# A change to a kernel

A Trainium2 kernel in raw Bass. Each change is traced through the code before it is run; then its result is given, and at the end why.

## The inputs

From the reference program:

~~~python
kernel_name = 'mk_seq_preln_d1_jaxref_r8_72e79f'
~~~

The reference program's inputs, by name, type and shape:

~~~text
L0_attn_x: float32 [2, 1024, 128]
L0_attn_W_attn: float32 [128, 384]
L0_attn_b_attn: float32 [384]
L0_attn_W_proj: float32 [128, 128]
L0_attn_b_proj: float32 [128]
L0_ffn_Wg: float32 [8, 128]
L0_ffn_W1: float32 [8, 512, 128]
L0_ffn_b1: float32 [8, 512]
L0_ffn_Wo: float32 [128, 256]
L0_ffn_bo: float32 [128]
~~~

## The kernel

This version passes the check below. Parts that the changes do not touch are left out, as marked.

~~~python
import concourse.bass as bass
from concourse import mybir
# ... lines 3 to 9 stand in the diff
AX = mybir.AxisListType
P = 128
B, T, C = 2, 1024, 128
H, DH = 16, 8
WIN, POOLED, LEVELS = 64, 8, 4
NB = T // WIN
GH = 4
NG = H // GH
UNITS = B * NG
# ... lines 19 to 30 stand in the diff
C_PADMASK = C_BAND + WIN
C_POOLW = C_PADMASK + NB * LK
C_DEN = C_POOLW + 1
C_IOTA = C_DEN + GH * DH
C_NONPAD = C_IOTA + E
C_ONES = C_NONPAD + NB * LK
C_SEL = C_ONES + P
C_HEAD = C_SEL + 2
C_COLS = C_HEAD + GH
def shape_constants(np):
# ... lines 41 to 47 stand in the diff
    weight = POOLED * 2.0 ** ((np.arange(P) % LK) // POOLED)
    c[:, C_POOLW] = weight
    for j in range(GH):
        c[j * LK:(j + 1) * LK, C_DEN + j * DH:C_DEN + (j + 1) * DH] = weight[:LK, None]
# ... lines 52 to 55 left out
    for r in range(2 * GH):
        c[SR + r, C_HEAD + r % GH] = 1.0
    return c
GENERAL = {"bias", "xT", "qk", "kp", "v", "pv", "guard", "shiftT", "proj", "w1", "w2", "x2T", "gatelog", "hidT", "y"}
ACT_LAST = {"v", "hidT"}
# ... lines 61 to 71 stand in the diff
        if k % 4 == 1 and norms:
# ... lines 73 to 122 stand in the diff
                s.append(("y", t - 1))
    return s + [("hidT", B * TT - 1), ("y", B * TT - 1)]
SCHEDULE = schedule()
GEN = [s for s in SCHEDULE if s[0] in GENERAL]
GEN_AT = {s: n for n, s in enumerate(GEN)}
GEN_BANKS = 3
SCORE_BANKS = 3
HID_BANKS = 5
P_RING = 4
# ... lines 132 to 137 stand in the diff
        def sb(name, shape, dt=F32):
            return ctx.enter_context(nc.sbuf_tensor(name, shape, dt))
        def sem(name):
# ... lines 141 to 148 stand in the diff
        bv_hi = sb("bv_hi", [2, C], F32R)
        bv_lo = sb("bv_lo", [2, C])
        xres = sb("xres", [P, B * TT, C])
        xnorm = sb("xnorm", [P, B * TT, C])
# ... lines 153 to 178 left out
        qst = [sb(f"qst{i}", [P, T], F32R) for i in range(2)]
        qmk = [sb(f"qmk{i}", [P, GH, T], F32R) for i in range(2)]
        kst = [sb(f"kst{i}", [P, PAD + T], F32R) for i in range(2)]
        pks = sb("pks", [SR, NB * LK], F32R)
        pkm = [sb(f"pkm{i}", [P, NB, GH, LK], F32R) for i in range(2)]
        vaug = [sb(f"vaug{i}", [P, NB // 2, GH, WIN]) for i in range(2)]
        work = sb("work", [P, P_RING * 512 + 2 * NB * WIN])
        prob = [work[:, i * 512:(i + 1) * 512].rearrange("p (c j q) -> p c j q", c=2, j=GH) for i in range(P_RING)]
# ... lines 187 to 194 stand in the diff
        rstd = sb("rstd", [P, TT])
        nhalf = sb("nhalf", [P, TT])
        w1_stage = [xpool[:, :, :, :].rearrange("p (t a) l k -> p t (a l k)", t=4), kpool[:, :].rearrange("p (t c) -> p t c", t=4),
                    xnorm[:, 0:4, :], xnorm[:, 4:8, :]]
# ... lines 199 to 207 left out
        x2T = [(xT_hi, xT_lo), (kst[0], kst[1])]
        glog = sb("glog", [P, TT, E])
        gtop = sb("gtop", [P, TT, 8])
        gidx = sb("gidx", [P, TT, 8], U32)
        gidx_f = sb("gidx_f", [P, TT, TOPK])
        gexp = sb("gexp", [P, TT, E])
        gsel = sb("gsel", [P, 2, TT, E])
        gsum = sb("gsum", [P, 4, TT])
        comb = sb("comb", [P, B * TT, E])
        csum = sb("csum", [P, B * TT])
# ... lines 218 to 224 left out
        def gen_bank(step):
            return bank[5 + GEN_AT[step] % GEN_BANKS]
        x_in = [sem(f"x_in{b}") for b in range(3)]
# ... lines 228 to 233 stand in the diff
        wqkv_ready = sem("wqkv_ready")
        gen_full = sem("gen_full")
        gen_hi = sem("gen_hi")
        gen_dve = sem("gen_dve")
        gen_act = sem("gen_act")
        veps_ready, rstd_ready, xn_ready, ln2_ready = sem("veps_ready"), sem("rstd_ready"), sem("xn_ready"), sem("ln2_ready")
        xb_ready = sem("xb_ready")
        pool_ready, shift_ready = sem("pool_ready"), sem("shift_ready")
        qst_in = [sem(f"qst_in{i}") for i in range(2)]
        kst_in = [sem(f"kst_in{i}") for i in range(2)]
        qmk_in = [sem(f"qmk_in{i}") for i in range(2)]
        pkm_in = [sem(f"pkm_in{i}") for i in range(2)]
        shift_in = [sem(f"shift_in{i}") for i in range(2)]
        pks_in = sem("pks_in")
        score_full, exp_done, out_done, norm_done, vaug_ready = (sem(n) for n in ("score_full", "exp_done", "out_done", "norm_done", "vaug_ready"))
        w1_fixed = sem("w1_fixed")
        gl_ready, gsub_ready, gexp_ready, comb_ready = (sem(n) for n in ("gl_ready", "gsub_ready", "gexp_ready", "comb_ready"))
        hid_full, sig_done, hid_done, acc_done = (sem(n) for n in ("hid_full", "sig_done", "hid_done", "acc_done"))
        out_sent = [sem(f"out_sent{i}") for i in range(2)]
        dve_step, pool_step = sem("dve_step"), sem("pool_step")
        def wait_gen_done(eng, step):
            kind = step[0] in ACT_LAST
            n = sum((s[0] in ACT_LAST) == kind for s in GEN[:GEN_AT[step] + 1])
            eng.wait_ge(gen_act if kind else gen_dve, n)
        def wait_gen_full(eng, step):
            eng.wait_ge(gen_full, GEN_AT[step] + 1)
        def wait_gen_hi(eng, step):
            eng.wait_ge(gen_hi, sum(s[0] in ACT_FIRST for s in GEN[:GEN_AT[step] + 1]))
# ... lines 262 to 268 stand in the diff
            xv = x_d.rearrange("b (t p) c -> b p t c", p=P)
            sp.dma_start(xres[:, 0:TT // 2, :], xv[0, :, 0:TT // 2, :]).then_inc(x_in[0], 16)
            sp.dma_start(const[:, :], const_d).then_inc(const_in, 16)
            sp.dma_start(xres[:, TT // 2:TT, :], xv[0, :, TT // 2:TT, :]).then_inc(x_in[1], 16)
            sp.dma_start(xres[:, TT:2 * TT, :], xv[1]).then_inc(x_in[2], 16)
            sp.dma_start(wproj[:, :], wproj_d).then_inc(late_in, 16)
            sp.dma_start(bproj_b[:, :], bproj_d.partition_broadcast(P)).then_inc(late_in, 16)
            sp.dma_start(bo_b[:, :], bo_d.partition_broadcast(P)).then_inc(late_in, 16)
            sp.dma_start(wo_raw[:, :], wo_d).then_inc(late_in, 16)
            sp.dma_start(wg_raw[:, :], wg_d).then_inc(late_in, 16)
            def move(dst, src):
                return sp.dma_start(dst.bitcast(F32), src.bitcast(F32))
            def load_w1(n):
                sp.dma_start(w1_stage[n % STAGES], w1_d[n].rearrange("(t p) c -> p t c", p=P)).then_inc(w1_in[n % STAGES], 16)
            def load_stacks(u):
                b, g, s = u // NG, u % NG, u % 2
                rows = slice(g * GH * DH, (g + 1) * GH * DH)
                wait_gen_done(sp, ("qk", b, 0, 1))
                if u < 2:
                    sp.wait_ge(zero_ready, 1 + u)
                else:
                    sp.wait_ge(score_full, (u - 2) * SPU + 2)
                for n, src in enumerate((q_hi, q_hi, q_lo)):
                    move(qst[s][n * 32:(n + 1) * 32, :], src[rows, :]).then_inc(qst_in[s], 16)
                if u:
                    wait_unit_loads(sp, u - 1, PKM)
                wait_gen_done(sp, ("kp", b))
                for n, src in enumerate((kpool_hi, kpool_lo, kpool_hi)):
                    move(pks[n * 32:(n + 1) * 32, :], src[rows, :]).then_inc(pks_in, 16)
                sp.wait_ge(pks_in, 48 * (u + 1))
                for j in range(GH):
                    move(pkm[s][j:SR:GH, :, j, :], pks[j:SR:GH, :].rearrange("p (c k) -> p c k", k=LK)).then_inc(pkm_in[s], 16)
            def load_local(u):
                g, s = u % NG, u % 2
                rows = slice(g * GH * DH, (g + 1) * GH * DH)
                if u >= 2:
                    sp.wait_ge(score_full, (u - 1) * SPU)
                for n, src in enumerate((k_hi, k_lo, k_hi)):
                    move(kst[s][n * 32:(n + 1) * 32, PAD:], src[rows, :]).then_inc(kst_in[s], 16)
                wait_unit_loads(sp, u, QST)
                for j in range(GH):
                    move(qmk[s][j:SR:GH, j, :], qst[s][j:SR:GH, :]).then_inc(qmk_in[s], 16)
# ... lines 311 to 339 stand in the diff
            for t in range(B * TT):
                wait_gen_done(sp, ("y", t))
                sp.dma_start(out_d[t // TT, (t % TT) * P:(t % TT + 1) * P, :], yout[t % 2][:, :]).then_inc(out_sent[t % 2], 16)
            for i in range(2):
                sp.wait_ge(out_sent[i], 16 * B * TT // 2)
        @block.gpsimd
        def _(gp):
            steps = [0]
            def then(ins):
                steps[0] += 1
# ... lines 350 to 357 stand in the diff
                gp.wait_ge(late_in, 80)
                gp.tensor_tensor(xres[:, b * TT:(b + 1) * TT, :], xres[:, b * TT:(b + 1) * TT, :],
                                 bproj_b[:, :].unsqueeze(1).broadcast_to([P, TT, C]), ALU.add).then_inc(xb_ready, 1)
            def values_of(hu):
                u, h = hu // 2, hu % 2
                b, g = u // NG, u % NG
                if hu == 0 or hu == UNITS:
                    for n in range(2):
                        wait_gen_done(gp, ("v", b, n))
                if hu >= 2:
                    gp.wait_ge(out_done, 4 * (hu - 1))
# ... lines 369 to 373 left out
            def blank_keys(i):
                then(gp.memset(pkm[i][:, :, :, :].bitcast(F32), 0.0))
                then(gp.memset(kst[i][:, 0:PAD].bitcast(F32), 0.0))
                then(gp.memset(kst[i][SR:SR + 2, :].bitcast(F32), 1.0))
                for j in range(GH):
                    then(gp.tensor_copy(pkm[i][SR:SR + 2 * GH, :, j, :],
                                        const[SR:SR + 2 * GH, C_HEAD + j:C_HEAD + j + 1].unsqueeze(2).broadcast_to([2 * GH, NB, LK])))
# ... lines 381 to 390 stand in the diff
                then(gp.memset(vaug[i][:, :, :, :], 0.0))
                for j in range(GH):
                    ins = gp.memset(vaug[i][:, :, j, 32 + j * DH:32 + (j + 1) * DH], 1.0)
# ... lines 394 to 400 left out
            n_ln = 2
            def fix_w1(n):
                st = w1_stage[n % STAGES]
                wait_gen_done(gp, ("bias",))
                gp.wait_ge(w1_in[n % STAGES], 16 * (n // STAGES + 1))
                then(gp.tensor_tensor(st[:, :, 0:C - 1], st[:, :, 0:C - 1], st[:, :, C - 1:C].broadcast_to([P, 4, C - 1]), ALU.subtract))
                gp.tensor_copy(st[:, :, C - 1:C], b1_col[:, 4 * n:4 * n + 4].unsqueeze(2)).then_inc(w1_fixed, 1)
            adds = 0
            for step in SCHEDULE:
                if step[0] == "norm":
# ... lines 411 to 429 stand in the diff
                    then(gp.memset(wg_raw[:, C - 1:C], 0.0))
                    for n in range(STAGES):
                        fix_w1(n)
                elif step[0] == "w1" and step[1] >= STAGES:
                    fix_w1(step[1])
                elif step[0] == "hidden" and step[2] > 0:
                    _, t, e = step
                    gp.wait_ge(hid_done, t * E + e + 1)
                    if e > 1:
                        gp.wait_ge(acc_done, adds)
                    adds += 1
                    gp.tensor_tensor(gacc[t % 2][:, :], gacc[t % 2][:, :], gtmp[(adds - 1) % TMP_RING][:, :], ALU.add).then_inc(acc_done, 1)
        @block.scalar
        def _(act):
# ... lines 444 to 448 left out
            for step in SCHEDULE:
                kind = step[0]
                if kind == "xT":
                    _, b, n = step
# ... lines 453 to 456 left out
                elif kind == "qk":
                    _, b, t, n = step
# ... lines 459 to 464 left out
                    act.activation(arena[:, 2 * t, 512 * n:512 * (n + 1)], gen_bank(step)[:, :], ACT.Identity,
                                   bias=bias_col[:, t:t + 1]).then_inc(gen_hi, 1)
                elif kind == "v":
                    _, b, n = step
# ... lines 469 to 480 left out
                elif kind == "x2T":
                    _, b, n = step
                    wait_gen_full(act, step)
                    act.activation(x2T[b][0][:, PAD + 512 * n:PAD + 512 * (n + 1)], gen_bank(step)[:, :], ACT.Copy).then_inc(gen_hi, 1)
                elif kind == "score":
                    _, u, i = step
                    act.wait_ge(score_full, sc + 1)
                    if i < 2:
                        if u >= 2:
                            act.wait_ge(out_done, 8 * (u - 1))
                        act.activation(probp[u % 2][:, 8 * i:8 * (i + 1), :],
                                       bank[sc % SCORE_BANKS][:, :].rearrange("p (c q) -> p c q", q=WIN), ACT.Exp).then_inc(exp_done, 1)
                    else:
                        if lo >= P_RING:
                            act.wait_ge(out_done, lo - P_RING + 1)
                        act.activation(prob[lo % P_RING][:, :, :, :],
                                       bank[sc % SCORE_BANKS][:, :].rearrange("p (c j q) -> p c j q", c=2, j=GH), ACT.Exp).then_inc(exp_done, 1)
                        lo += 1
                    sc += 1
                elif kind == "norm":
                    _, u, h = step
                    hu, rows, cols = 2 * u + h, slice(32 * (u % NG), 32 * (u % NG + 1)), slice(512 * h, 512 * (h + 1))
                    act.wait_ge(out_done, 4 * (hu + 1))
                    if u == NG and h == 0:
# ... lines 505 to 511 stand in the diff
                    act.wait_ge(hid_full, hn + 1)
                    if hn == 0:
                        act.wait_ge(out_done, 8 * UNITS)
                    if hn >= SIG_RING:
                        act.wait_ge(hid_done, hn - SIG_RING + 1)
                    act.activation(sig[hn % SIG_RING][:, :], bank[hn % HID_BANKS][:, HID:2 * HID], ACT.Sigmoid).then_inc(sig_done, 1)
# ... lines 518 to 526 left out
        def _(dve):
            steps = [0]
            def then(ins):
                steps[0] += 1
# ... lines 531 to 556 stand in the diff
                return ap.rearrange("p (g d j) -> p g d j", g=NG, j=GH)
            def weights():
                dve.memset(xT_hi[:, 0:PAD].bitcast(F32), 0.0)
# ... lines 560 to 563 left out
                dve.tensor_scalar(by_row(wqkv[:, 0:C]), by_d(wattn[:, 0:C]), QSCALE, None, ALU.mult)
                dve.tensor_copy(by_row(wqkv[:, C:2 * C]), by_d(wattn[:, C:2 * C]))
                then(dve.tensor_copy(wqkv[:, 2 * C:3 * C], wattn[:, 2 * C:3 * C]))
                then(dve.tensor_copy(wqkv_hi[:, :], wqkv[:, :]))
# ... lines 568 to 583 stand in the diff
                    bk = gen_bank(step)
                    (wait_gen_hi if kind in ACT_FIRST else wait_gen_full)(dve, step)
                if kind == "bias":
                    dve.tensor_copy(bias_col[:, :], bk[:, 0:2])
                    dve.tensor_copy(b1_col[:, :], bk[:, P:P + 4 * E]).then_inc(gen_dve, 1)
# ... lines 589 to 592 left out
                elif kind == "stat":
                    _, b, n = step
# ... lines 595 to 598 left out
                elif kind == "xT":
                    _, b, n = step
                    if b:
                        dve.wait_ge(pool_ready, b)
                    cols = slice(PAD + 512 * n, PAD + 512 * (n + 1))
# ... lines 604 to 622 left out
                elif kind == "qk":
                    _, b, t, n = step
                    cols = slice(512 * n, 512 * (n + 1))
# ... lines 626 to 635 left out
                elif kind == "pv":
# ... lines 637 to 643 left out
                    for ci in range(4):
                        src = slice(ci * LK, (ci + 1) * LK)
# ... lines 646 to 650 left out
                elif kind == "guard":
                    _, u, m = step
# ... lines 653 to 659 left out
                    dve.tensor_reduce(mx[0:WIN, :, :], sc[0:WIN, :, 0, :, 0, :], AX.X, ALU.max)
                    dve.tensor_reduce(mx[WIN:P, :, :], sc[WIN:P, :, 1, :, 0, :], AX.X, ALU.max).then_inc(gen_dve, 1)
                elif kind == "shift":
                    u = step[1]
# ... lines 664 to 681 stand in the diff
                    _, b, n = step
                    tiles = slice(b * TT + 4 * n, b * TT + 4 * n + 4)
# ... lines 684 to 693 stand in the diff
                    dve.tensor_tensor(w1T_lo[:, step[1], :], bk[:, :], w1T_hi[:, step[1], :].bitcast(F32), ALU.subtract).then_inc(gen_dve, 1)
                elif kind == "w2":
                    dve.tensor_copy(woT[:, :, :], bk[:, 0:HID].rearrange("p (a c) -> p a c", a=2))
                    then(dve.tensor_copy(wgT[:, :], bk[:, HID:HID + E]))
                    then(dve.tensor_copy(wgT_hi[:, :], wgT[:, :]))
                    dve.tensor_tensor(wgT_lo[:, :], wgT[:, :], wgT_hi[:, :].bitcast(F32), ALU.subtract).then_inc(gen_dve, 1)
                elif kind == "x2T":
                    _, b, n = step
                    cols = slice(PAD + 512 * n, PAD + 512 * (n + 1))
                    dve.tensor_tensor(x2T[b][1][:, cols], bk[:, :], x2T[b][0][:, cols].bitcast(F32), ALU.subtract).then_inc(gen_dve, 1)
# ... lines 704 to 733 stand in the diff
                    if e == 0:
                        if t >= 2:
                            wait_gen_full(dve, ("hidT", t - 2))
# ... lines 737 to 742 left out
                    dve.scalar_tensor_tensor(dst[:, :], bank[hn % HID_BANKS][:, 0:HID], comb[:, t, e:e + 1], sig[hn % SIG_RING][:, :],
                                             ALU.mult, ALU.mult).then_inc(hid_done, 1)
# ... lines 745 to 754 left out
        def _(pe):
# ... lines 756 to 761 left out
            for step in SCHEDULE:
                kind = step[0]
                if kind in GENERAL:
                    bk = gen_bank(step)
# ... lines 766 to 773 left out
                elif kind == "xT":
                    _, b, n = step
                    pe.wait_ge(xn_ready, 2 * b + n + 1)
# ... lines 777 to 780 left out
                elif kind == "qk":
                    _, b, t, n = step
                    pe.wait_ge(xt_ready, 2 * b + n + 1)
                    cols = slice(PAD + 512 * n, PAD + 512 * (n + 1))
                    ins = split3(bk[:, :], (wq, wk)[t], (xT_hi[:, cols], xT_lo[:, cols]))
                elif kind == "kp":
                    pe.wait_ge(pool_ready, step[1] + 1)
                    ins = split3(bk[:, :], wk, tuple(x[:, :, :].rearrange("p c k -> p (c k)") for x in (xpool_hi, xpool_lo)))
                elif kind == "v":
                    _, b, n = step
                    pe.wait_ge(cst_ready, 1)
                    pe.wait_ge(xt_ready, 2 * b + n + 1)
                    for i in range(4):
                        t = 4 * n + i
                        rows = slice(PAD + t * P, PAD + (t + 1) * P)
                        out = bk[:, i * C:(i + 1) * C]
                        split3(out, (xT_hi[:, rows], xT_lo[:, rows]), wv, stop=False)
                        ins = pe.matmul(out, rows2[:, NB * LK:NB * LK + P], bv2[:, :], start=False, stop=True)
                elif kind == "pv":
                    b = step[1]
                    for i in range(4):
                        out = bk[:, i * C:(i + 1) * C]
                        split3(out, tuple(x[:, 4 * i:4 * i + 4, :].rearrange("p c k -> p (c k)") for x in (xpool_hi, xpool_lo)), wv, stop=False)
                        ins = pe.matmul(out, rows2[:, 4 * i * LK:4 * (i + 1) * LK], bv2[:, :], start=False, stop=True)
                elif kind == "guard":
                    _, u, m = step
                    wait_unit_loads(pe, u, QST, PKM)
                    for i in range(2):
                        t = 2 * m + i
                        ins = pe.matmul(bk[:, i * 256:(i + 1) * 256], qst[u % 2][0:SR, t * P:(t + 1) * P],
# ... lines 811 to 820 stand in the diff
                        ins = pe.matmul(bk[:, i * C:(i + 1) * C], attT[:, t * P:(t + 1) * P], wproj[:, :], start=True, stop=True)
                elif kind == "w1":
                    pe.wait_ge(w1_fixed, step[1] + 1)
                    if step[1] == 0:
                        wait_unit_loads(pe, UNITS - 1, QST, KST)
                        wait_unit_loads(pe, UNITS - 2, QST, KST)
                    for i in range(4):
                        ins = pe.transpose(bk[:, i * P:(i + 1) * P], w1_stage[step[1] % STAGES][:, i, :], ident)
                elif kind == "w2":
                    pe.wait_ge(w1_fixed, STAGES)
# ... lines 831 to 833 left out
                elif kind == "x2T":
                    _, b, n = step
# ... lines 836 to 855 left out
                elif kind == "score":
                    _, u, i = step
                    s = u % 2
                    out = bank[sc % SCORE_BANKS]
                    if sc >= SCORE_BANKS:
                        pe.wait_ge(exp_done, sc - SCORE_BANKS + 1)
                    if i == 0:
                        wait_unit_loads(pe, u, SHIFT)
                    if i < 2:
                        for k in range(8):
                            c = 8 * i + k
                            ins = pe.matmul(out[:, k * WIN:(k + 1) * WIN], pkm[s][0:SR + 2 * GH, c, :, :].rearrange("p j k -> p (j k)"),
                                            qst[s][0:SR + 2 * GH, c * WIN:(c + 1) * WIN], start=True, stop=True)
# ... lines 869 to 886 stand in the diff
                            pe.wait_ge(norm_done, hu - 1)
                    if k == 0 and u % NG == 0:
                        wait_gen_done(pe, ("pv", u // NG))
# ... lines 890 to 897 left out
                elif kind == "hidden":
                    _, t, e = step
# ... lines 900 to 917 left out
def kernel(**inputs):
# ... lines 919 to 923 left out
    for name in _INS:
        a = np.ascontiguousarray(inputs[name])
        arrays[name] = a
        args.append(nc.dram_tensor(name, a.shape, mybir.dt.from_np(a.dtype), kind="ExternalInput").ap())
    arrays["shape_constants"] = shape_constants(np)
    args.append(nc.dram_tensor("shape_constants", (P, C_COLS), F32, kind="ExternalInput").ap())
    args.append(nc.dram_tensor("out", (B, T, C), F32, kind="ExternalOutput").ap())
# ... lines 931 to 933 left out
~~~

## The check

Each version is built for the chip and then run in the instruction-level simulator with its race detector on. The run must end, and the outputs must be finite and agree with the reference within bounds. A version can fail by a data race, a semaphore race, a deadlock, NaN or inf, wrong values, a read of memory that it has not written, or a refusal by the build. The simulator fills memory that was never written with NaN and refuses most reads of bytes that still belong to an earlier tile. The race detector takes semaphore waits and drains, with what follows from them, as order. Queue order serves between TensorE's matmuls and transposes, except in the row-tile case below; on another engine it does not order a compute instruction's write after an earlier compute instruction's read, whatever the distance. It also counts as data races, when nothing orders them, two engines on one PSUM bank and 32-partition quadrant, reads included; two matmuls from different row tiles of one tiling mode into one bank and quadrant; and two Pool instructions in which different Q7 cores both read or both write the same 16 partitions, the cores being counted from each operand's start partition. A wait on an engine's compute instruction covers its earlier compute instructions. Most reads of SBUF or PSUM bytes last written under another tensor's name are refused, padding included.

## Change 1, to the kernel above

~~~diff
--- before.py
+++ after.py
@@ -3,7 +3,6 @@
 from contextlib import ExitStack
 F32 = mybir.dt.float32
 F32R = mybir.dt.float32r
-BF16 = mybir.dt.bfloat16
 U32 = mybir.dt.uint32
 ALU = mybir.AluOpType
 ACT = mybir.ActivationFunctionType
@@ -19,12 +18,12 @@
 LK = LEVELS * POOLED
 TT = T // P
 SLOTS = 3
-SR = SLOTS * GH * DH
+HR = GH * DH
+SR = SLOTS * HR
 E, HID = 8, 256
 TOPK = 2
 LN_EPS, GATE_EPS = 1e-5, 1e-9
 QSCALE = 1.0 / float(DH) ** 0.5
-MASKED = -1.0e30
 PAD = WIN
 C_IDENT = 0
 C_BAND = C_IDENT + P
@@ -41,7 +40,7 @@
     c = np.zeros((P, C_COLS), np.float32)
     c[:, C_IDENT:C_IDENT + P] = np.eye(P)
     key, qry = np.arange(P)[:, None], np.arange(WIN)[None, :]
-    c[:, C_BAND:C_BAND + WIN] = np.where((key > qry) & (key <= qry + WIN), 0.0, MASKED)
+    c[:, C_BAND:C_BAND + WIN] = np.where((key > qry) & (key <= qry + WIN), np.finfo(np.float32).max, 0.0)
     blk, lev = np.arange(NB)[:, None, None], np.arange(LEVELS)[None, :, None]
     real = np.broadcast_to(blk >= 2 ** lev, (NB, LEVELS, POOLED)).reshape(-1)
     c[:, C_PADMASK:C_PADMASK + NB * LK] = real
@@ -61,11 +60,13 @@
 ACT_FIRST = {"xT", "qk", "w1", "x2T"}
 SPU = 2 + NB // 2
 def schedule():
-    s = [("stat", 0, 0), ("weights",), ("apply", 0, 0), ("stat", 0, 1), ("xT", 0, 0), ("apply", 0, 1), ("bias",), ("xT", 0, 1)]
-    s += [("qk", 0, t, n) for t in range(2) for n in range(2)] + [("pool", 0), ("constants",), ("kp", 0)]
-    s += [("v", 0, 0), ("v", 0, 1), ("pv", 0)]
+    s = [("stat", 0, 0), ("stat", 0, 1), ("weights",), ("apply", 0, 0), ("xT", 0, 0), ("apply", 0, 1), ("bias",), ("xT", 0, 1)]
+    s += [("qk", 0, t, n) for n in range(2) for t in range(2)] + [("pool", 0), ("kp", 0), ("constants",)]
+    s += [("pv", 0), ("v", 0, 0), ("v", 0, 1)]
     s += [("guard", 0, m) for m in range(4)] + [("shift", 0), ("shiftT", 0)]
-    local, norms = [], []
+    unmasked, local, norms = [], [], []
+    def mask():
+        s.append(("mask",) + unmasked.pop(0))
     def attend():
         u, k = local.pop(0)
         s.append(("out", u, k))
@@ -73,50 +74,52 @@
             s.append(norms.pop(0))
         if k % 4 == 3:
             norms.append(("norm", u, k // 4))
+    beside = {
+        0: {0: [("stat", 1, 0)], 1: [("apply", 1, 0)], 2: [("stat", 1, 1)], 3: [("apply", 1, 1)]},
+        NG - 2: {3: [("xT", 1, 0)], 4: [("xT", 1, 1)], 5: [("pool", 1)], 6: [("qk", 1, 0, 0), ("qk", 1, 1, 0)],
+                 7: [("qk", 1, 0, 1), ("qk", 1, 1, 1)], 8: [("kp", 1)]},
+        NG - 1: {7: [("v", 1, 0)], 8: [("v", 1, 1)]},
+        NG: {3: [("div", 0, 0)], 4: [("div", 0, 1), ("proj", 0, 0)], 5: [("div", 0, 2)], 6: [("div", 0, 3), ("proj", 0, 1)], 8: [("stat2", 0, 0)], 9: [("apply2", 0, 0)]},
+        NG + 1: {0: [("stat2", 0, 1)], 3: [("apply2", 0, 1)], 5: [("x2T", 0, 0)], 7: [("x2T", 0, 1)]},
+        NG + 2: {8: [("w2",)], 9: [("gatelog", 0)]},
+        NG + 3: {0: [("gate", 0, 0)], 1: [("gate", 0, 1)], 3: [("gate", 0, 2)], 5: [("gate", 0, 3)]}}
+    for i in range(E):
+        beside[UNITS - 1].setdefault(i + 1, []).append(("w1", i))
     for u in range(UNITS):
-        last_b0, last = u == NG - 1, u == UNITS - 1
         for i in range(SPU):
             s.append(("score", u, i))
+            if unmasked:
+                mask()
             if i >= 2:
                 local.append((u, i - 2))
+                unmasked.append((u, i - 2))
             if len(local) > 2:
                 attend()
-            if u == 0:
-                s += {0: [("stat", 1, 0)], 1: [("apply", 1, 0)], 2: [("stat", 1, 1)], 3: [("apply", 1, 1)]}.get(i, [])
-            if last_b0:
-                s += {0: [("xT", 1, 0), ("xT", 1, 1)], 1: [("qk", 1, 0, 0), ("qk", 1, 0, 1)], 2: [("qk", 1, 1, 0)],
-                      3: [("qk", 1, 1, 1), ("pool", 1)], 4: [("kp", 1)], 8: [("v", 1, 0)], 9: [("v", 1, 1)]}.get(i, [])
-            elif not last:
-                first = 4 if u == 0 else 1
+            s += beside.get(u, {}).get(i, [])
+            if u + 1 < UNITS:
+                first = 4 if u == 0 else 3 if u == NG - 1 else 1
                 if first <= i < first + 4:
                     s.append(("guard", u + 1, i - first))
                 if i == first + 3:
                     s.append(("shift", u + 1))
                 if i == first + 5:
                     s.append(("shiftT", u + 1))
-            if u == NG:
-                s += {5: [("ln2", 0, 0)], 6: [("ln2", 0, 1)], 7: [("x2T", 0, 0)], 8: [("x2T", 0, 1)]}.get(i, [])
-            if u == NG + 1 and i == 8:
-                s.append(("w2",))
-            if u == NG + 2:
-                s += {7: [("gatelog", 0)], 8: [("gate", 0)]}.get(i, [])
-            if last and i >= 1:
-                s += [("w1", i - 1)] if i < E else [("w1", E - 1)] if i == E else []
-        if last_b0 or last:
+        if u % NG == NG - 1:
+            mask()
+            if u == NG - 1:
+                s.append(("pv", 1))
             while local:
                 attend()
             s += norms
             norms.clear()
-            s += [("div", u // NG, 0), ("div", u // NG, 1)]
-        if last_b0:
-            s += [("guard", u + 1, m) for m in range(4)] + [("shift", u + 1), ("pv", 1)]
-            s += [("shiftT", u + 1), ("proj", 0, 0), ("proj", 0, 1)]
-    extra = {(0, 4): [("proj", 1, 0)], (0, 5): [("proj", 1, 1)], (1, 0): [("ln2", 1, 0)], (1, 2): [("ln2", 1, 1)],
-             (1, 5): [("x2T", 1, 0)], (2, 0): [("x2T", 1, 1)], (2, 2): [("gatelog", 1)], (2, 4): [("gate", 1)]}
+    s += [("div", 1, h) for h in range(4)]
+    beside = {(0, 4): [("proj", 1, 0)], (0, 5): [("proj", 1, 1)], (0, 6): [("stat2", 1, 0)], (1, 0): [("apply2", 1, 0)],
+              (1, 2): [("stat2", 1, 1)], (1, 6): [("apply2", 1, 1)], (2, 1): [("x2T", 1, 0)], (2, 6): [("x2T", 1, 1)],
+              (3, 2): [("gatelog", 1)], (3, 6): [("gate", 1, 0)], (4, 2): [("gate", 1, 1)], (4, 6): [("gate", 1, 2)], (5, 2): [("gate", 1, 3)]}
     for t in range(B * TT):
         for e in range(E):
             s.append(("hidden", t, e))
-            s += extra.get((t, e), [])
+            s += beside.get((t, e), [])
             if t and e == 3:
                 s.append(("hidT", t - 1))
             if t and e == 5:
@@ -132,6 +135,7 @@
 SIG_RING = 3
 TMP_RING = 4
 STAGES = 4
+LN_TILES = TT // 2
 def build(nc, x_d, wattn_d, battn_d, wproj_d, bproj_d, wg_d, w1_d, b1_d, wo_d, bo_d, const_d, out_d):
     ctx = ExitStack()
     with ctx:
@@ -141,8 +145,7 @@
             return ctx.enter_context(nc.semaphore(name))
         const = sb("const", [P, C_COLS])
         ident = const[:, C_IDENT:C_IDENT + P]
-        ident_bf = sb("ident_bf", [P, P], BF16)
-        band_bf = sb("band_bf", [P, WIN], BF16)
+        band = const[:, C_BAND:C_BAND + WIN]
         rows2 = sb("rows2", [2, NB * LK + P], F32R)
         bv2 = sb("bv2", [2, C], F32R)
         bv_raw = sb("bv_raw", [2, C])
@@ -187,8 +190,8 @@
         probp = [work[:, P_RING * 512 + i * T:P_RING * 512 + (i + 1) * T].rearrange("p (c q) -> p c q", q=WIN) for i in range(2)]
         lmax = sb("lmax", [P, TT, GH, LEVELS])
         nshift = sb("nshift", [P, GH, TT])
-        nshift_hi = sb("nshift_hi", [GH * TT, P], F32R)
-        nshift_lo = sb("nshift_lo", [GH * TT, P], F32R)
+        nshift_parts = sb("nshift_parts", [P, 2, GH, TT], F32R)
+        nshiftT = sb("nshiftT", [2 * GH * TT, P], F32R)
         stats = sb("stats", [P, TT, 6])
         mv = sb("mv", [P, TT, 2])
         veps = sb("veps", [P, TT])
@@ -228,6 +231,7 @@
         const_in, wattn_in, late_in = sem("const_in"), sem("wattn_in"), sem("late_in")
         w1_in = [sem(f"w1_in{i}") for i in range(STAGES)]
         cst_ready = sem("cst_ready")
+        mask_done = sem("mask_done")
         xt_ready = sem("xt_ready")
         div_done = sem("div_done")
         zero_ready = sem("zero_ready")
@@ -262,7 +266,7 @@
         def wait_unit_loads(eng, u, *sems):
             for pair, n in sems:
                 eng.wait_ge(pair[u % 2], 16 * n * (u // 2 + 1))
-        QST, KST, QMK, PKM, SHIFT = (qst_in, 3), (kst_in, 3), (qmk_in, 4), (pkm_in, 4), (shift_in, 4)
+        QST, KST, QMK, PKM, SHIFT = (qst_in, 3), (kst_in, 3), (qmk_in, 4), (pkm_in, 4), (shift_in, 2)
         block = ctx.enter_context(nc.Block())
         @block.sync
         def _(sp):
@@ -311,29 +315,36 @@
             def load_shift(u):
                 s = u % 2
                 wait_gen_done(sp, ("shiftT", u))
-                for n, src in enumerate((nshift_hi, nshift_lo)):
-                    move(qmk[s][SR + n:SR + n + 1, :, :].rearrange("p j (i q) -> p (j i) q", q=P), src[:, :])\
-                      .then_inc(shift_in[s], 16)
-                    move(qst[s][SR + n * GH:SR + (n + 1) * GH, :].rearrange("p (i q) -> p i q", q=P), src[:, :])\
-                      .then_inc(shift_in[s], 16)
+                move(qmk[s][SR:SR + 2, :, :], nshiftT[:, :]).then_inc(shift_in[s], 16)
+                move(qst[s][SR:SR + 2 * GH, :], nshiftT[:, :]).then_inc(shift_in[s], 16)
+            load_stacks(0)
+            load_local(0)
             for u in range(UNITS):
-                if u % NG == 0:
-                    load_stacks(u)
-                    load_local(u)
-                if (u + 1) % NG:
-                    if u:
-                        load_stacks(u + 1)
+                if u + 1 == NG:
                     load_shift(u)
-                    if u == 0:
-                        load_stacks(u + 1)
+                    load_stacks(u + 1)
                     load_local(u + 1)
+                elif u == 0:
+                    load_stacks(1)
+                    load_shift(0)
+                    load_local(1)
+                    load_stacks(2)
+                elif u == NG:
+                    load_stacks(u + 1)
+                    load_shift(u)
+                    load_local(u + 1)
+                    load_stacks(u + 2)
                 else:
                     load_shift(u)
-                if u == NG:
-                    wait_gen_full(sp, ("pv", 1))
-                    wait_gen_full(sp, ("x2T", 0, 1))
-                    for i in range(STAGES):
-                        load_w1(i)
+                    if u + 1 < UNITS:
+                        load_local(u + 1)
+                    if u + 2 < UNITS and u + 2 != NG:
+                        load_stacks(u + 2)
+                    if u + 1 == UNITS - 1:
+                        wait_gen_full(sp, ("pv", 1))
+                        wait_gen_full(sp, ("x2T", 0, 1))
+                        for i in range(STAGES):
+                            load_w1(i)
             for n in range(STAGES, E):
                 wait_gen_done(sp, ("w1", n - STAGES))
                 load_w1(n)
@@ -350,8 +361,9 @@
                 ins.then_inc(pool_step, 1)
                 gp.wait_ge(pool_step, steps[0])
             then(gp.memset(nhalf[:, :], -0.5))
-            def rstd_of(n, cols):
-                gp.wait_ge(veps_ready, n)
+            def rstd_of(n):
+                cols = slice(LN_TILES * (n % 2), LN_TILES * (n % 2 + 1))
+                gp.wait_ge(veps_ready, n + 1)
                 gp.tensor_tensor(rstd[:, cols], veps[:, cols], nhalf[:, cols], ALU.pow).then_inc(rstd_ready, 1)
             def add_bproj(b):
                 gp.wait_ge(xn_ready, 2 * (b + 1))
@@ -381,10 +393,10 @@
             def blank_queries(i):
                 gp.memset(qmk[i][:, :, :].bitcast(F32), 0.0).then_inc(zero_ready, 1)
                 gp.wait_ge(zero_ready, i + 1)
+            rstd_of(0)
+            rstd_of(1)
             gp.wait_ge(const_in, 16)
             blank_keys(0)
-            rstd_of(1, slice(0, TT // 2))
-            rstd_of(2, slice(0, TT // 2))
             blank_queries(0)
             then(gp.memset(vwin[0:WIN, 0, :], 0.0))
             for i in range(2):
@@ -411,19 +423,14 @@
                     hu = 2 * step[1] + step[2]
                     if hu + 2 < 2 * UNITS and hu + 2 != UNITS and hu + 2 != UNITS + 1:
                         values_of(hu + 2)
+                elif step[0] in ("stat", "stat2") and step[1:] != (0, 0) and step != ("stat", 0, 1) or step == ("stat2", 0, 0):
+                    rstd_of(n_ln)
+                    n_ln += 1
                 elif step == ("apply", 1, 1):
-                    n_ln += 1
-                    rstd_of(n_ln, slice(0, TT // 2))
                     add_bproj(1)
-                elif step == ("apply", 1, 0):
-                    n_ln += 1
-                    rstd_of(n_ln, slice(0, TT // 2))
                 elif step == ("v", 1, 1):
                     values_of(UNITS)
                     values_of(UNITS + 1)
-                elif step[0] == "ln2":
-                    n_ln += 1
-                    rstd_of(n_ln, slice(0, TT // 2))
                 elif step[0] == "w2":
                     gp.wait_ge(late_in, 80)
                     then(gp.tensor_tensor(wg_raw[:, 0:C - 1], wg_raw[:, 0:C - 1], wg_raw[:, C - 1:C].broadcast_to([E, C - 1]), ALU.subtract))
@@ -505,7 +512,7 @@
                         wait_gen_full(act, ("proj", 0, 1))
                     act.activation(attT[rows, cols], bank[3 + hu % 2][0:32, :], ACT.Copy)
                     act.activation(denom[rows, cols], bank[3 + hu % 2][32:64, :], ACT.Copy).then_inc(norm_done, 1)
-                elif kind == "gate":
+                elif kind == "gate" and step[2] == 0:
                     act.wait_ge(gsub_ready, step[1] + 1)
                     act.activation(gexp[:, :, :], gexp[:, :, :], ACT.Exp).then_inc(gexp_ready, 1)
                 elif kind == "hidden":
@@ -531,26 +538,30 @@
                 ins.then_inc(dve_step, 1)
                 dve.wait_ge(dve_step, steps[0])
             def statistics(tiles):
-                if lns[0]:
-                    dve.wait_ge(xn_ready, min(lns[0], 2 * B))
-                if lns[0] > 2 * B:
-                    dve.wait_ge(ln2_ready, lns[0] - 2 * B)
+                done = lns[0] - 1
+                if done > 0:
+                    dve.wait_ge(xn_ready, min(done, 2 * B))
+                if done > 2 * B:
+                    dve.wait_ge(ln2_ready, done - 2 * B)
+                o = LN_TILES * (lns[0] % 2)
                 for i, t in enumerate(tiles):
-                    ins = dve.bn_stats(stats[:, i, :], xres[:, t, :])
+                    ins = dve.bn_stats(stats[:, o + i, :], xres[:, t, :])
                 then(ins)
-                for i in range(len(tiles)):
-                    ins = dve.bn_aggr(mv[:, i, :], stats[:, i, :])
+                for i in range(LN_TILES):
+                    ins = dve.bn_aggr(mv[:, o + i, :], stats[:, o + i, :])
                 then(ins)
-                dve.tensor_scalar(veps[:, 0:len(tiles)], mv[:, 0:len(tiles), 1], LN_EPS, None, ALU.add).then_inc(veps_ready, 1)
+                dve.tensor_scalar(veps[:, o:o + LN_TILES], mv[:, o:o + LN_TILES, 1], LN_EPS, None, ALU.add).then_inc(veps_ready, 1)
                 lns[0] += 1
             def normalise(tiles):
-                dve.wait_ge(rstd_ready, lns[0])
+                o = LN_TILES * (lns[1] % 2)
+                lns[1] += 1
+                dve.wait_ge(rstd_ready, lns[1])
                 for i, t in enumerate(tiles):
-                    ins = dve.tensor_scalar(xnorm[:, t, :], xres[:, t, :], mv[:, i, 0:1], rstd[:, i:i + 1], ALU.subtract, ALU.mult)
+                    ins = dve.tensor_scalar(xnorm[:, t, :], xres[:, t, :], mv[:, o + i, 0:1], rstd[:, o + i:o + i + 1], ALU.subtract, ALU.mult)
                 return ins
             def tiles_of(b, n):
                 return range(b * TT + 4 * n, b * TT + 4 * n + 4)
-            lns = [0]
+            lns = [0, 0]
             def by_d(ap):
                 return ap.rearrange("p (g j d) -> p g d j", g=NG, j=GH)
             def by_row(ap):
@@ -568,16 +579,44 @@
                 dve.tensor_tensor(wqkv_lo[:, :], wqkv[:, :], wqkv_hi[:, :].bitcast(F32), ALU.subtract).then_inc(wqkv_ready, 1)
             def constants():
                 dve.wait_ge(const_in, 16)
-                dve.tensor_copy(ident_bf[:, :], ident)
-                dve.tensor_copy(band_bf[:, :], const[:, C_BAND:C_BAND + WIN])
                 dve.tensor_copy(rows2[:, :], const[0:2, C_NONPAD:C_NONPAD + NB * LK + P])
                 then(dve.tensor_copy(bv_hi[:, :], bv_raw[:, :]))
                 then(dve.tensor_tensor(bv_lo[:, :], bv_raw[:, :], bv_hi[:, :].bitcast(F32), ALU.subtract))
                 then(dve.tensor_scalar(bv_lo[:, :], bv_lo[:, :], const[0:2, C_SEL + 1:C_SEL + 2], None, ALU.mult))
                 dve.scalar_tensor_tensor(bv2[:, :], bv_hi[:, :].bitcast(F32), const[0:2, C_SEL:C_SEL + 1], bv_lo[:, :], ALU.mult, ALU.add)\
                    .then_inc(cst_ready, 1)
+            def gate(b, part):
+                tiles = slice(b * TT, (b + 1) * TT)
+                if part == 0:
+                    wait_gen_done(dve, ("gatelog", b))
+                    for t in range(TT):
+                        ins = dve.max(gtop[:, t, :], glog[:, t, :])
+                    then(ins)
+                    dve.tensor_tensor(gexp[:, :, :], glog[:, :, :], gtop[:, :, 0:1].broadcast_to([P, TT, E]), ALU.subtract).then_inc(gsub_ready, 1)
+                if part == 1:
+                    for t in range(TT):
+                        ins = dve.max_index(gidx[:, t, :], gtop[:, t, :], glog[:, t, :])
+                    then(ins)
+                    then(dve.tensor_copy(gidx_f[:, :, :], gidx[:, :, 0:TOPK]))
+                    for k in range(TOPK):
+                        ins = dve.tensor_tensor(gsel[:, k, :, :], gidx_f[:, :, k:k + 1].broadcast_to([P, TT, E]),
+                                                const[:, C_IOTA:C_IOTA + E].unsqueeze(1).broadcast_to([P, TT, E]), ALU.is_equal)
+                    then(ins)
+                if part == 2:
+                    dve.wait_ge(gexp_ready, b + 1)
+                    then(dve.tensor_reduce(gsum[:, 0, :], gexp[:, :, :], AX.X, ALU.add))
+                    then(dve.reciprocal(gsum[:, 1, :], gsum[:, 0, :]))
+                    dve.tensor_tensor(gexp[:, :, :], gexp[:, :, :], gsum[:, 1, :].unsqueeze(2).broadcast_to([P, TT, E]), ALU.mult)
+                    then(dve.tensor_tensor(gsel[:, 0, :, :], gsel[:, 0, :, :], gsel[:, 1, :, :], ALU.add))
+                    then(dve.tensor_tensor(gexp[:, :, :], gexp[:, :, :], gsel[:, 0, :, :], ALU.mult))
+                if part == 3:
+                    then(dve.tensor_reduce(gsum[:, 2, :], gexp[:, :, :], AX.X, ALU.add))
+                    then(dve.tensor_scalar(gsum[:, 2, :], gsum[:, 2, :], GATE_EPS, None, ALU.add))
+                    then(dve.reciprocal(gsum[:, 3, :], gsum[:, 2, :]))
+                    then(dve.tensor_tensor(comb[:, tiles, :], gexp[:, :, :], gsum[:, 3, :].unsqueeze(2).broadcast_to([P, TT, E]), ALU.mult))
+                    then(dve.tensor_reduce(csum[:, tiles], comb[:, tiles, :], AX.X, ALU.add))
             then(dve.memset(xpool[:, :, :, :], 0.0))
-            hn = 0
+            hn = lo = 0
             for step in SCHEDULE:
                 kind = step[0]
                 if kind in GENERAL and kind not in ACT_LAST:
@@ -664,18 +703,26 @@
                     wait_gen_done(dve, ("guard", u, 3))
                     if u:
                         wait_gen_full(dve, ("shiftT", u - 1))
-                    dve.tensor_reduce(nshift[:, :, :].rearrange("p j i -> p i j"), lmax[:, :, :, :], AX.X, ALU.min, negate=True)\
+                    then(dve.tensor_reduce(nshift[:, :, :].rearrange("p j i -> p i j"), lmax[:, :, :, :], AX.X, ALU.min, negate=True))
+                    then(dve.tensor_copy(nshift_parts[:, 0, :, :], nshift[:, :, :]))
+                    dve.tensor_tensor(nshift_parts[:, 1, :, :], nshift[:, :, :], nshift_parts[:, 0, :, :].bitcast(F32), ALU.subtract)\
                        .then_inc(shift_ready, 1)
                 elif kind == "shiftT":
                     u = step[1]
                     if u:
                         wait_unit_loads(dve, u - 1, SHIFT)
-                    then(dve.tensor_copy(nshift_hi[:, :], bk[0:GH * TT, 0:P]))
-                    dve.tensor_tensor(nshift_lo[:, :], bk[0:GH * TT, 0:P], nshift_hi[:, :].bitcast(F32), ALU.subtract).then_inc(gen_dve, 1)
+                    dve.tensor_copy(nshiftT[:, :], bk[0:2 * GH * TT, 0:P]).then_inc(gen_dve, 1)
+                elif kind == "mask":
+                    _, u, k = step
+                    dve.wait_ge(exp_done, u * SPU + 2 + k + 1)
+                    dve.tensor_tensor(prob[lo % P_RING][:, :, :, :].rearrange("p c j q -> p (c j) q"),
+                                      prob[lo % P_RING][:, :, :, :].rearrange("p c j q -> p (c j) q"),
+                                      band.unsqueeze(1).broadcast_to([P, 2 * GH, WIN]), ALU.min).then_inc(mask_done, 1)
+                    lo += 1
                 elif kind == "div":
                     _, b, h = step
-                    cols = slice(512 * h, 512 * (h + 1))
-                    dve.wait_ge(norm_done, 2 * NG * b + 2 * NG - 1 + h)
+                    cols = slice(256 * h, 256 * (h + 1))
+                    dve.wait_ge(norm_done, 2 * NG * b + 2 * NG - 1 + h // 2)
                     then(dve.reciprocal(denom[:, cols], denom[:, cols]))
                     dve.tensor_tensor(attT[:, cols], attT[:, cols], denom[:, cols], ALU.mult).then_inc(div_done, 1)
                 elif kind == "proj":
@@ -684,10 +731,12 @@
                     dve.wait_ge(xb_ready, b + 1)
                     dve.tensor_tensor(xres[:, tiles, :], xres[:, tiles, :], bk[:, :].rearrange("p (t c) -> p t c", t=4), ALU.add)\
                        .then_inc(gen_dve, 1)
-                elif kind == "ln2":
+                elif kind == "stat2":
                     _, b, n = step
                     wait_gen_done(dve, ("proj", b, n))
                     statistics(tiles_of(b, n))
+                elif kind == "apply2":
+                    _, b, n = step
                     then(normalise(tiles_of(b, n)))
                     dve.memset(xnorm[:, b * TT + 4 * n:b * TT + 4 * n + 4, C - 1:C], 1.0).then_inc(ln2_ready, 1)
                 elif kind == "w1":
@@ -704,30 +753,7 @@
                 elif kind == "gatelog":
                     dve.tensor_copy(glog[:, :, :], bk[:, 0:TT * E].rearrange("p (t e) -> p t e", e=E)).then_inc(gen_dve, 1)
                 elif kind == "gate":
-                    b = step[1]
-                    wait_gen_done(dve, ("gatelog", b))
-                    for t in range(TT):
-                        ins = dve.max(gtop[:, t, :], glog[:, t, :])
-                    then(ins)
-                    for t in range(TT):
-                        dve.max_index(gidx[:, t, :], gtop[:, t, :], glog[:, t, :])
-                    dve.tensor_tensor(gexp[:, :, :], glog[:, :, :], gtop[:, :, 0:1].broadcast_to([P, TT, E]), ALU.subtract).then_inc(gsub_ready, 1)
-                    dve.wait_ge(gexp_ready, b + 1)
-                    then(dve.tensor_copy(gidx_f[:, :, :], gidx[:, :, 0:TOPK]))
-                    for k in range(TOPK):
-                        dve.tensor_tensor(gsel[:, k, :, :], gidx_f[:, :, k:k + 1].broadcast_to([P, TT, E]),
-                                                const[:, C_IOTA:C_IOTA + E].unsqueeze(1).broadcast_to([P, TT, E]), ALU.is_equal)
-                    then(dve.tensor_reduce(gsum[:, 0, :], gexp[:, :, :], AX.X, ALU.add))
-                    then(dve.reciprocal(gsum[:, 1, :], gsum[:, 0, :]))
-                    dve.tensor_tensor(gexp[:, :, :], gexp[:, :, :], gsum[:, 1, :].unsqueeze(2).broadcast_to([P, TT, E]), ALU.mult)
-                    then(dve.tensor_tensor(gsel[:, 0, :, :], gsel[:, 0, :, :], gsel[:, 1, :, :], ALU.add))
-                    then(dve.tensor_tensor(gexp[:, :, :], gexp[:, :, :], gsel[:, 0, :, :], ALU.mult))
-                    then(dve.tensor_reduce(gsum[:, 2, :], gexp[:, :, :], AX.X, ALU.add))
-                    then(dve.tensor_scalar(gsum[:, 2, :], gsum[:, 2, :], GATE_EPS, None, ALU.add))
-                    then(dve.reciprocal(gsum[:, 3, :], gsum[:, 2, :]))
-                    then(dve.tensor_tensor(comb[:, b * TT:(b + 1) * TT, :], gexp[:, :, :],
-                                           gsum[:, 3, :].unsqueeze(2).broadcast_to([P, TT, E]), ALU.mult))
-                    then(dve.tensor_reduce(csum[:, b * TT:(b + 1) * TT], comb[:, b * TT:(b + 1) * TT, :], AX.X, ALU.add))
+                    gate(*step[1:])
                 elif kind == "hidden":
                     _, t, e = step
                     dve.wait_ge(sig_done, hn + 1)
@@ -811,10 +837,10 @@
                                         pkm[u % 2][0:SR, 2 * t:2 * t + 2, :, :].rearrange("p c j k -> p (c j k)"), start=True, stop=True)
                 elif kind == "shiftT":
                     pe.wait_ge(shift_ready, step[1] + 1)
-                    ins = pe.transpose(bk[0:GH * TT, 0:P], nshift[:, :, :].rearrange("p j i -> p (j i)"), ident)
+                    ins = pe.transpose(bk[0:2 * GH * TT, 0:P], nshift_parts[:, :, :, :].bitcast(F32).rearrange("p n j i -> p (n j i)"), ident)
                 elif kind == "proj":
                     _, b, n = step
-                    pe.wait_ge(div_done, 2 * b + n + 1)
+                    pe.wait_ge(div_done, 4 * b + 2 * n + 2)
                     pe.wait_ge(late_in, 80)
                     for i in range(4):
                         t = 4 * n + i
@@ -869,18 +895,17 @@
                     else:
                         if i == 2:
                             wait_unit_loads(pe, u, KST, QMK)
-                        pe.matmul(out[:, :], ident_bf[:, :], band_bf[:, :].unsqueeze(1).broadcast_to([P, 2 * GH, WIN]), start=True, stop=False)
                         for k in range(2):
                             c = 2 * (i - 2) + k
                             ins = pe.matmul(out[:, k * 256:(k + 1) * 256], kst[s][0:SR + 2, c * WIN:c * WIN + P],
-                                            qmk[s][0:SR + 2, :, c * WIN:(c + 1) * WIN], start=False, stop=(k == 1))
+                                            qmk[s][0:SR + 2, :, c * WIN:(c + 1) * WIN], start=True, stop=True)
                     ins.then_inc(score_full, 1)
                     sc += 1
                 elif kind == "out":
                     _, u, k = step
                     hu = 2 * u + k // 4
                     ob = bank[3 + hu % 2]
-                    pe.wait_ge(exp_done, u * SPU + 2 + k + 1)
+                    pe.wait_ge(mask_done, lo + 1)
                     if k % 4 == 0:
                         pe.wait_ge(vaug_ready, hu + 1)
                         if hu >= 2:
~~~

### Trace

1. The diff, in order.
   - BF16, MASKED and the bf16 identity and band go. `HR` is added with `SR = SLOTS * HR` (still 96). `C_BAND` becomes FLT_MAX or 0.
   - `schedule()`: both stats come first, qk is n-outer, `constants` follows `kp`, `pv 0` precedes `v 0`, and there are new `mask`, `stat2`/`apply2`, four `div` and four `gate` steps.
   - `nshift_hi`/`nshift_lo` become `nshift_parts` and `nshiftT`; the semaphore `mask_done` is new; SHIFT drops from 4 to 2.
   - The sync load order is rewritten, with w1 loads at u = 6.
   - Pool: `rstd_of` alternates halves by n.
   - DVE: statistics use two halves, `gate()` is in parts, and `mask` is an in-place min.
   - PE: a 64-row shiftT, a new proj count, no mask matmul, and `out` waits on `mask_done`.

2. Layer-norm halves. Does the third statistics call overwrite a live half? Calls 0 and 1 use columns 0–3 and 4–7 with no wait. Call 2 has `done = 1` and waits `xn_ready` 1, the end of the first normalise. Call 7 has `done = 6`: `xn_ready` 4 and `ln2_ready` 2, so normalise 5 has ended, the last user of its half. On Pool, calls 0 and 1 are explicit and `n_ln` runs 2 to 7. The `or step == ("stat2", 0, 0)` admits the one that `step[1:] != (0, 0)` drops. Closed by these counts.

3. Mask order. At u=0, i=2 `unmasked` gets (0,0). At i=3 `mask()` emits it. At i=4 mask (0,1) is emitted and then `out (0,0)`. At the unit end one entry remains, and the next unit's i=0 pops it. At u=3 and u=7 the explicit `mask()` pops it before the remaining outs. DVE `lo` counts in exp order and waits `exp_done` at `u * SPU + 2 + k + 1`. PE then waits `mask_done, lo + 1`, which carries `exp_done` through DVE. PE's own `lo` is on left-out, unchanged lines. ACT reuses a slot after `out_done, lo - P_RING + 1`, which follows the mask. The min turns a masked exponential into 0. Closed.

4. The two local score matmuls both use `start=True` on separate 256-column halves. The Trainium skill's PSUM page says the flag clears bits and not data, and nothing accumulates afterwards. Closed.

5. Shift path. `nshift_parts` as `(n j i)` gives 64 columns, so the transpose writes `bk[0:64, 0:P]`. `nshiftT` row n·32 + j·8 + i, column q, streams as (n, j, i, q), the order of `qmk[SR:SR+2]` as [2,4,1024] and of `qst[SR:SR+8]` as [8,1024]. All hold 8192 elements. Row SR+r pairs with `C_HEAD + r % GH`, still true. Two DMAs match SHIFT = 2. The next `nshift` write waits for `shiftT u-1` full, and PE got there through `shift_ready`, so the DVE reads are covered. Whether the builder balances rows of 1024 against 128 is not shown; the earlier [4,8,128] against [32,128] shows that unequal ranks are taken.

6. Sync order. The sequence is stacks0, local0, stacks1, shift0, local1, stacks2; shift1, local2, stacks3; shift2, local3; shift3, stacks4, local4; stacks5, shift4, local5, stacks6; shift5, local6, stacks7; shift6, local7, w1; shift7. The old loop gives the same order, except that stacks1 stood after shift0 and w1 came after local5. Can stacks2 hang? It waits `score_full` 2, which needs shift0, issued earlier. w1 waits `x2T (0,1)` in unit 5. No cycle there.

7. `qk 1` moves to unit 2 and may overwrite q and k while unit 3's loads read them. The waits would stand in left-out lines of the qk branches. The loads of unit 3 need only `score_full` 12 and 20, both reached before unit 2's i=6, so a wait for them there could be met. Whether one exists is not shown.

8. Now `constants` and `pv`. The start of the schedule is now `[("pool", 0), ("kp", 0), ("constants",)]` then `[("pv", 0), ("v", 0, 0), ("v", 0, 1)]`. Who orders the PE reads of `rows2` and `bv2` in `pv`? The writers are DVE's `dve.tensor_copy(rows2[:, :], ...)` and the last `scalar_tensor_tensor(bv2 ...)` with `.then_inc(cst_ready, 1)`. The PE branch for `v` has `pe.wait_ge(cst_ready, 1)`. The `pv` branch is printed whole, and it holds only `b = step[1]`, the split3 calls and `pe.matmul(out, rows2[:, 4 * i * LK:4 * (i + 1) * LK], bv2[:, :], start=False, stop=True)`. It has no wait. Formerly `v (0,0)` came earlier on PE and its wait served `pv` too; the swap removes that cover for batch 0.

9. Could another wait cover it? General steps number xT 0, bias 1, xT 2, qk 3–6, kp 7, pv 8, v 9–10. With three banks, pv's bank is 5 + 8 % 3 = 7, last used by step 5, `qk (0,0,1)`. The bank wait would be on left-out lines, but that step's evacuation precedes `constants` on DVE. Even kp's evacuation precedes `constants` in DVE's order, so no evacuation count up to kp carries these writes. `pool_ready` is needed by kp, which is also before. The `cst_ready` wait inside `v` suggests that PE has no general earlier wait on it. So nothing printed orders the pair.

10. Timing of the pair. After kp's matmuls PE goes straight on to pv: one split3, then the bias matmul. DVE must first evacuate kp and then run the dependent operations of `constants`, each held by `dve_step`. The PE read therefore probably comes before the writes, and the contents of `bv2` may then be NaN fill. The unordered pair is on PE reads and DVE writes of `rows2` and `bv2`, certain on every schedule; the unwritten read depends on timing.

11. Remaining places. `div` has four parts of 256 columns, and `proj` waits `4b + 2n + 2`, the two quarters it reads. `div` waits `norm_done` at 8b + 7 + h//2, matching the two norms of the last unit. `norm (4,0)` falls at unit 4, i=9, after `proj (0,1)` at i=6, so ACT's `wait_gen_full` there is met. ACT runs only for gate part 0, once per batch. Part 2 waits `gexp_ready`, and `gate (1,3)` at (5,2) precedes token tile 8. Pool's stop in `values_of` at `v (1,1)` needs `out_done` 32, reached without Pool, since `values_of(7)` comes with norm (2,1) at unit 3, i=5. These close.

12. Weighing. The fault is `pv (0)` reading `rows2` and `bv2` with no wait on `cst_ready`, met before any attention step. Its nature is two unordered accesses to SBUF by PE and DVE, so a data race is the forecast. A report as a read of unwritten memory, or as NaN, is the next likeliest, because the read probably runs first. The qk overwrite and the DMA shapes rank below, resting on unseen lines.

Verdict before the run: it fails with a data race (chance of passing: 6 in 100).

### Result

The version read memory that it had not written, or went out of bounds.

~~~text
RuntimeError: Attempt to read data for sbuf tensor rows2 (id: 7) accessed memory that's uninitialized
~~~

## Trying a fix

Steps 8 to 10 found this fault: the tensor `rows2` in the message is the one that PE's `pv` for batch 0 reads in its bias matmul after `("pv", 0)` moved ahead of `("v", 0, 0)`. The repair gives the `pv` branch the `cst_ready` wait that `v` has, which covers `bv2` too.

~~~diff
--- before.py
+++ after.py
@@ -825,4 +825,5 @@
                 elif kind == "pv":
                     b = step[1]
+                    pe.wait_ge(cst_ready, 1)
                     for i in range(4):
                         out = bk[:, i * C:(i + 1) * C]
~~~

The last operation of `constants` raises `cst_ready` after the writes of `rows2` and `bv2`, so both are ordered before the bias matmul. No cycle arises: DVE reaches `constants` after evacuating `kp`, which PE issued before `pv`, and the count 1 holds for batch 1. A second fault may have been hidden, chiefly the earlier overwrite of q and k or the reshaped shift DMAs, both partly on left-out lines. Passing remains the likelier outcome. Chance of passing: 77 in 100.

The patched version passed the check.

The pass confirms that ordering `pv` after `constants` removes the refusal; no second fault showed in the simulator, and the patched version was not run on a chip. This is a cure and keeps the new schedule. It gives up the overlap of the first `split3` in `pv` of batch 0 with `constants`; the later ones follow the first bias matmul on PE in any case. The wait could instead stand just before the bias matmul. The text before the run places the reshaped shift DMAs partly on left-out lines. That is not so: `load_shift` and the tensors it moves are printed, and only the builder's treatment of the shapes was not shown. The one in `v`, which follows on PE, is now redundant.

## Why change 1 failed

The checker's rule on unwritten reads decides the message. Before the change `v` of batch 0 came first, and its wait covered the later `pv` in PE's program order. The missing order comes from the code, and the Trainium skill's architecture page calls unsynchronised access to one memory a real hazard: a chip could add stale rows into the values (not run).

The trace in hindsight. Steps 8 and 9 reached the cause and their numbers hold: `pv` is general step 8, in bank 7, and no printed wait carries `cst_ready` to it. The error is in the weighing of step 12. Step 10 found that the read "probably comes before the writes", yet step 12 ranked "two unordered accesses" first. Both steps named the unwritten read, but step 12 put it second. That gave too little weight to these being the first writes of `rows2`: a read that runs ahead of them meets unwritten memory there and then, and the check refuses that by itself.

Step 10 named `bv2` as the buffer that may hold NaN fill. `rows2` is written earlier in `constants()`, and even that write was too late.

Step 12 is also wrong to rest the DMA shapes on unseen lines: step 5 had them from printed lines and left open only what the builder does. The patched version keeps those shapes and the moved `qk 1` of step 7, and it passed the check. The waits in the `qk` branches remain on left-out lines.

To carry over. When steps are reordered, check for each one-time constant that the reading engine still passes a wait that covers its writes, at or before the step that is now its first reader. If the unordered write is the buffer's first and the reader has less work ahead of it, expect an unwritten read before a race report.
